# A change to a kernel

A Trainium2 kernel in raw Bass. Each change is traced through the code before it is run; then its result is given, and at the end why.

## The inputs

From the reference program:

~~~python
kernel_name = 'mk_xattn_ffn_d2_seqx_r4_d12f69'
~~~

The reference program's inputs, by name, type and shape:

~~~text
x: float32 [8, 256, 512]
ctx_2048: float32 [8, 256, 512]
L0_xattn_time_decay: float32 [512]
L0_xattn_time_first: float32 [512]
L0_ffn_sw1: float32 [256, 512]
L0_ffn_swg: float32 [256, 512]
L0_ffn_sw2: float32 [512, 256]
L0_ffn_rw1: float32 [16, 256, 128]
L0_ffn_rwg: float32 [16, 256, 128]
L0_ffn_rw2: float32 [16, 128, 256]
L0_ffn_Wg: float32 [16, 512]
L0_ffn_Wdown: float32 [128, 512]
L0_ffn_Wup: float32 [512, 128]
L0_ffn_biases: float32 [16]
L1_xattn_Wh: float32 [4, 128, 128]
L1_xattn_wg_w: float32 [512, 512]
L1_xattn_wo_w: float32 [512, 512]
L1_xattn_gn_gamma: float32 [512]
L1_xattn_gn_beta: float32 [512]
L1_ffn_Wsh_up: float32 [2, 512, 256]
L1_ffn_Wsh_down: float32 [2, 256, 512]
L1_ffn_Wrt_up: float32 [16, 512, 256]
L1_ffn_Wrt_down: float32 [16, 256, 512]
L1_ffn_W_router: float32 [512, 16]
~~~

## The kernel

This version passes the check below. Parts that the changes do not touch are left out, as marked.

~~~python
from contextlib import ExitStack
import concourse.bass as bass
from concourse import mybir
F32 = mybir.dt.float32
F32R = mybir.dt.float32r
BF16 = mybir.dt.bfloat16
I32 = mybir.dt.int32
U32 = mybir.dt.uint32
ALU = mybir.AluOpType
ACT = mybir.ActivationFunctionType
AX_X = mybir.AxisListType.X
P = 128
B, S, D = 8, 256, 512
T = B * S
NT = T // P
GT = 4
GW = GT * P
NG = NT // GT
KD = D // P
LAT, HID, E0 = 128, 256, 16
TOP0 = 8
SCALE0 = 2.5
HJ = HID // P
E1 = 16
SLOTS = 2 * NT + E1 - 1
LN_EPS = 1e-5
NEVER = -1e38
class Ticks:
    def __init__(self, sem, base=0):
        self.sem, self.base, self.n = sem, base, 0
# ... lines 31 to 34 left out
def product(pe, out, w, x, first=True, last=True):
    pe.matmul(out, w[0], x[0], start=first, stop=False)
    pe.matmul(out, w[0], x[1], start=False, stop=False)
    return pe.matmul(out, w[1], x[0], start=False, stop=last)
def whole(ap):
    return ap.bitcast(F32)
class Memory:
    def __init__(self, nc, ctx):
        self.nc, self.ctx, self.sems = nc, ctx, []
    def sb(self, name, shape, dtype=F32):
        return self.ctx.enter_context(self.nc.sbuf_tensor(name, shape, dtype))
    def pair(self, name, shape):
        return self.sb(name + "_hi", shape, F32R), self.sb(name + "_lo", shape, F32R)
    def bank(self, name, dtype=F32):
        return self.ctx.enter_context(self.nc.psum_tensor(name, [P, 512], dtype))
    def sem(self, name):
        self.sems.append(self.ctx.enter_context(self.nc.semaphore(name)))
        return self.sems[-1]
def wait_count(eng, sem, count):
    if not isinstance(count, int) or count > 0:
        eng.wait_ge(sem, count)
# ... lines 56 to 64 left out
def mix_stage(nc, kept, io):
    C_DOWN, C_SGATE, C_SUP, C_ROUTE = 0, LAT, LAT + HID, LAT + 2 * HID
    C_ALL = C_ROUTE + P
# ... lines 68 to 73 left out
    with ExitStack() as ctx:
        mem = Memory(nc, ctx)
        sb, sem = mem.sb, mem.sem
        front = mem.pair("w_front", [P, KD, C_ALL])
        raw = sb("w_raw", [P, 2, C_ROUTE + E0])
        shared_down = mem.pair("w_shared_down", [P, HJ, D])
        bias = sb("gate_bias", [P, E0])
# ... lines 81 to 89 left out
        minus_half = sb("minus_half", [P, GT])
        ctx_t = sb("ctx_t", [P, KD, GW])
        stats = sb("stats", [P, 2, GT, 6])
        meanvar = sb("meanvar", [P, 2, GT, 2])
        vareps = sb("vareps", [P, 2, GT])
        rstd = sb("rstd", [P, 2, GT])
        minus_mean = sb("minus_mean", [P, 2, GT])
        offset = sb("minus_mean_rstd", [P, 2, GT])
        xn = [sb(f"xn_{which}", [P, GT, D]) for which in range(2)]
# ... lines 99 to 107 left out
        logit_t = sb("logit_t", [E0, GW])
# ... lines 109 to 122 left out
        norm_bank = turn_bank + y_bank
# ... lines 124 to 126 left out
        set_dve, set_pool, set_act = sem("set_by_dve"), sem("set_by_pool"), sem("set_by_act")
        stats_ready, meanvar_ready, rstd_ready, vareps_ready, offset_ready, normed, turned = (
            [sem(f"{name}_{which}") for which in range(2)]
            for name in ("stats_ready", "meanvar_ready", "rstd_ready", "vareps_ready", "offset_ready", "normed", "turned"))
# ... lines 131 to 134 left out
        hi_ready, lo_ready = sem("xnt_hi_ready"), sem("xnt_lo_ready")
# ... lines 136 to 152 left out
        def flat(ap):
            return ap.rearrange("p c t -> p (c t)")
# ... lines 155 to 454 left out
        def _(pe):
# ... lines 456 to 510 left out
            def rows(g):
                pe.wait_ge(w_lo_ready, KD + HJ)
                for i in range(GT):
                    if i == 0:
                        pe.wait_ge(read_act, act_read(g, HIDDEN))
                    if i == 1:
                        pe.wait_ge(read_dve, dve_read(g, HIDDEN + 1))
                    if i == 2:
                        pe.wait_ge(read_act, act_read(g, HIDDEN + 2))
                    if i == 3:
                        pe.wait_ge(read_dve, dve_read(g, HIDDEN + 3))
                    for j in range(HJ):
                        if i == 0:
                            pe.wait_ge(hidden_ready, g * HJ + j + 1)
                        done = product(pe, out_bank[(ROWS + i) % 4][:, :],
                                       [h[:, j, i * P:(i + 1) * P] for h in hidp], [w[:, j, :] for w in shared_down],
                                       first=(j == 0), last=(j == HJ - 1))
                    done.then_inc(filled, 1)
# ... lines 529 to 560 left out
    for sem in sems:
        pool.sem_clear(sem)
def latent_moe_stage(nc, kept, io):
    HALVES = NG * HJ
    C_UP, C_GATE, C_DOWN = 0, HID, 2 * HID
    C_ALL = 2 * HID + HJ * LAT
    SPLIT_LAG, DOWN_LAG = 2, 4
    with ExitStack() as ctx:
        mem = Memory(nc, ctx)
        sb, sem = mem.sb, mem.sem
        latp = mem.pair("latent_p", [P, T])
        raw = sb("expert_raw", [P, 2, C_ALL])
# ... lines 573 to 599 left out
        def _(sp):
# ... lines 601 to 609 left out
        def _(pool):
# ... lines 611 to 627 left out
        def _(act):
# ... lines 629 to 668 left out
        def _(dve):
# ... lines 670 to 706 left out
        def _(pe):
# ... lines 708 to 745 left out
class Split:
    def __init__(self, mem, name, parts, raw=None, loaded=None):
        self.parts = parts
        self.raw = raw if raw is not None else mem.sb(name + "_raw", [P, len(parts), max(p[3] for p in parts)])
        self.first_loaded, self.rest_loaded = loaded or (mem.sem(name + "_first_loaded"), mem.sem(name + "_rest_loaded"))
        self.hi_ready, self.lo_ready = mem.sem(name + "_hi_ready"), mem.sem(name + "_lo_ready")
    def raw_part(self, n):
        _, hi, _, width = self.parts[n]
        flat = self.raw[:, n, 0:width]
        return flat.rearrange("p (k e) -> p k e", k=hi.shape[1]) if len(hi.shape) == 3 else flat
    def load(self, eng):
        for n, (src, hi, _, width) in enumerate(self.parts):
            out = self.raw_part(n) if len(src.shape) == 3 and len(hi.shape) == 3 else self.raw[:, n, 0:width]
            eng.dma_start(out, src).then_inc(self.rest_loaded if n else self.first_loaded, 16)
    def on_scalar(self, act, parts):
        for n in parts:
            if n == 0:
                act.wait_ge(self.first_loaded, 16)
            if n == 1:
                act.wait_ge(self.rest_loaded, 16 * (len(self.parts) - 1))
            act.activation(self.parts[n][1], self.raw_part(n), ACT.Copy).then_inc(self.hi_ready, 1)
    def on_pool(self, pool, parts):
        for n in parts:
            _, hi, lo, _ = self.parts[n]
            pool.wait_ge(self.hi_ready, n + 1)
            pool.tensor_tensor(lo, self.raw_part(n), whole(hi), ALU.subtract).then_inc(self.lo_ready, 1)
    def on_vector(self, dve, parts):
        for n in parts:
            _, hi, lo, _ = self.parts[n]
            dve.wait_ge(self.hi_ready, n + 1)
            dve.tensor_tensor(lo, self.raw_part(n), whole(hi), ALU.subtract).then_inc(self.lo_ready, 1)
class Norm:
    def __init__(self, mem, name, eps, passed):
        self.eps, self.passed = eps, passed
        self.stats = mem.sb(name + "_stats", [P, GT, 6])
        self.meanvar = mem.sb(name + "_meanvar", [P, GT, 2])
        self.vareps = mem.sb(name + "_vareps", [P, GT])
        self.rstd = mem.sb(name + "_rstd", [P, GT])
        self.minus_half = mem.sb(name + "_minus_half", [P, GT])
        self.stats_ready, self.meanvar_ready = mem.sem(name + "_stats_ready"), mem.sem(name + "_meanvar_ready")
        self.half_set, self.vareps_ready = mem.sem(name + "_half_set"), mem.sem(name + "_vareps_ready")
        self.rstd_ready, self.normed = mem.sem(name + "_rstd_ready"), mem.sem(name + "_normed")
    def pool_start(self, pool):
        pool.memset(self.minus_half[:, :], -0.5).then_inc(self.half_set, 1)
        pool.wait_ge(self.half_set, 1)
    def on_pool(self, pool, n):
        wait_alone(pool, self.meanvar_ready, n * GT + GT, self.passed)
        pool.tensor_scalar(self.vareps[:, :], self.meanvar[:, :, 1], self.eps, None, ALU.add).then_inc(self.vareps_ready, 1)
        pool.wait_ge(self.vareps_ready, n + 1)
        wait_count(pool, self.normed, n * GT)
        pool.tensor_tensor(self.rstd[:, :], self.vareps[:, :], self.minus_half[:, :], ALU.pow).then_inc(self.rstd_ready, 1)
    def stats_on_vector(self, dve, n, i, row):
        dve.bn_stats(self.stats[:, i, :], row).then_inc(self.stats_ready, 1)
    def meanvar_on_vector(self, dve, n, meanwhile=None):
        for i in range(GT):
            wait_alone(dve, self.stats_ready, n * GT + i + 1, self.passed)
            dve.bn_aggr(self.meanvar[:, i, :], self.stats[:, i, :]).then_inc(self.meanvar_ready, 1)
        if meanwhile is not None:
            meanwhile()
        dve.wait_ge(self.rstd_ready, n + 1)
# ... lines 806 to 811 stand in the diff
        mem = Memory(nc, ctx)
        sb, sem = mem.sb, mem.sem
        w_up, w_head, w_gate = mem.pair("w_up0", [P, D]), mem.pair("w_head", [P, D]), mem.pair("w_ogate", [P, KD, D])
        split = Split(mem, "query_w",
                      [(io["wup_t"], w_up[0][:, :], w_up[1][:, :], D),
                       (io["heads"].rearrange("h p e -> p h e"), w_head[0][:, :], w_head[1][:, :], D)]
                      + [(io["wg"][k * P:(k + 1) * P, :], w_gate[0][:, k], w_gate[1][:, k], D) for k in range(KD)])
        norm = Norm(mem, "query_norm", LN_EPS, kept.passed)
        accp = mem.pair("accp", [P, GW])
        xn = sb("xn2", [P, GT, D])
# ... lines 822 to 826 left out
        row_filled, row_added = sem("row_filled"), sem("row_added")
        turned, hi_ready, lo_ready = sem("turned2"), sem("xn2t_hi"), sem("xn2t_lo")
# ... lines 829 to 833 left out
        def _(pool):
# ... lines 835 to 843 left out
        def _(sp):
# ... lines 845 to 849 left out
        def _(act):
# ... lines 851 to 877 left out
        def _(dve):
# ... lines 879 to 904 left out
        def _(pe):
# ... lines 906 to 945 left out
def attention_stage(nc, kept, io):
    H2 = S // 2
    MASKED = S + H2
    with ExitStack() as ctx:
        mem = Memory(nc, ctx)
        sb, sem = mem.sb, mem.sem
# ... lines 952 to 979 left out
        def _(sp):
# ... lines 981 to 985 left out
        def _(pool):
# ... lines 987 to 999 left out
        def _(act):
# ... lines 1001 to 1051 left out
        def _(dve):
# ... lines 1053 to 1111 left out
        def _(pe):
# ... lines 1113 to 1153 left out
def load_shared(eng, kept, io):
    first, rest = kept.shared_loaded
    eng.dma_start(kept.shared_raw[:, 0, 0:KD * E1].rearrange("p (k e) -> p k e", k=KD),
                  io["w_router"].rearrange("(k p) e -> p k e", p=P)).then_inc(first, 16)
    for k in range(KD):
        eng.dma_start(kept.shared_raw[:, 1 + k, :], io["wsh_up"][k * P:(k + 1) * P, :]).then_inc(rest, 16)
    for j in range(2 * HID // P):
        eng.dma_start(kept.shared_raw[:, 1 + KD + j, :], io["wsh_down"][j * P:(j + 1) * P, :]).then_inc(rest, 16)
def output_stage(nc, kept, io):
    GN_EPS = 1e-3
    with ExitStack() as ctx:
        mem = Memory(nc, ctx)
        sb, sem = mem.sb, mem.sem
# ... lines 1167 to 1172 stand in the diff
        z = sb("z", [P, 2, GW])
# ... lines 1174 to 1177 left out
        turned, y_read, z_ready, z_hi, z_lo = sem("turned4"), sem("y_read"), sem("z_ready"), sem("z_hi"), sem("z_lo")
        row_filled, row_added = sem("row4_filled"), sem("row4_added")
# ... lines 1180 to 1183 left out
        def _(pool):
            norm.pool_start(pool)
            norm.on_pool(pool, 0)
            split.on_pool(pool, range(len(split.parts)))
# ... lines 1188 to 1197 stand in the diff
            split.on_scalar(act, range(len(split.parts)))
            act.wait_ge(small_loaded, 16)
            def scaled(g, c):
                n = g * KD + c
                act.wait_ge(turned, n + 1)
                wait_count(act, z_ready, n - 1)
                act.activation(yt[:, c % 2], turn_bank[c][:, :], ACT.Identity, scale=gamma_beta[:, 0, c:c + 1],
                               bias=gamma_beta[:, 1, c:c + 1]).then_inc(y_read, 1)
            def hi_part(g, slot, c):
# ... lines 1207 to 1209 left out
                act.activation(zp[slot][0][:, c], z[:, c % 2], ACT.Copy).then_inc(z_hi, 1)
            def gated(g, slot):
# ... lines 1212 to 1214 left out
                    hi_part(g, slot, c - 1)
# ... lines 1216 to 1221 stand in the diff
                for i in range(GT):
                    norm.stats_on_vector(dve, g, i, out_row(g, i))
                norm.meanvar_on_vector(dve, g, meanwhile)
                wait_count(dve, turned, g * KD)
# ... lines 1226 to 1232 left out
            def lo_part(g, slot, c):
                dve.wait_ge(z_hi, g * KD + c + 1)
                dve.tensor_tensor(zp[slot][1][:, c], z[:, c % 2], whole(zp[slot][0][:, c]), ALU.subtract).then_inc(z_lo, 1)
            def norms_and_gated(g, slot):
                if g + 1 < NG:
                    norms(g + 1, meanwhile=lambda: gate(g, 0))
                else:
                    gate(g, 0)
                for c in range(1, KD):
# ... lines 1242 to 1258 stand in the diff
                for c in range(KD):
                    wait_count(pe, y_read, (g - 1) * KD + c + 1)
                    for i in range(GT):
                        if c == 0:
                            pe.wait_ge(norm.normed, g * GT + i + 1)
                        done = pe.transpose(turn_bank[c][:, i * P:(i + 1) * P], yn[:, i, c * P:(c + 1) * P], kept.ident[:, :])
                    done.then_inc(turned, 1)
            def rows(g):
                pe.wait_ge(split.lo_ready, KD)
                for i in range(GT):
                    wait_count(pe, row_added, g * GT - GT + i + 1)
                    for k in range(KD):
                        if i == 0:
                            pe.wait_ge(z_lo, g * KD + k + 1)
                        done = product(pe, row_bank[i][:, :], [x[:, k, i * P:(i + 1) * P] for x in zp[g % 2]],
                                       [w[:, k] for w in w_out], first=(k == 0), last=(k == KD - 1))
                    done.then_inc(row_filled, 1)
# ... lines 1276 to 1280 left out
def route_stage(nc, kept, io):
    NH = 2 * HID // P
    CU, CD = KD * HID, HJ * D
    RING, SETS, BEFORE, LAST = 4, 4, 2, NG - 1
    with ExitStack() as ctx:
        mem = Memory(nc, ctx)
# ... lines 1287 to 1293 stand in the diff
        top8, index8 = sb("top8_5", [P, NT, 8]), sb("index8", [P, NT, 8], U32)
        route_gate, route_row = sb("route_gate", [P, 2, NT]), sb("route_row", [P, 2, NT], I32)
        slot_token, slot_expert, slot_place = (sb(n, [P, SLOTS], I32) for n in ("slot_token", "slot_expert", "slot_place"))
        slot_limit = sb("slot_limit", [P, E1], I32)
        expert_no, slot_no, lane_no = sb("expert_no", [P, E1]), sb("slot_no", [P, SLOTS]), sb("lane_no", [P, P])
        tile_ends, tile_no, row_no = sb("tile_ends", [P, NT + 1]), sb("tile_no", [P, NT]), sb("row_no", [P, 1])
# ... lines 1300 to 1350 stand in the diff
        member_ready, counted, ids_hot, ids_filled = sem("member_ready"), sem("counted"), sem("ids_hot"), sem("ids_filled")
# ... lines 1352 to 1364 left out
        def flat(ap):
            return ap.rearrange("p a b -> p (a b)")
        def turned_x(part, g, cols):
            if g < BEFORE:
                return xnt_early[g][part][:, :, cols]
# ... lines 1370 to 1382 stand in the diff
                    sp.wait_ge(logit_filled, g + 1)
                    sp.wait_ge(up_filled, (g + 1) * NH)
                if e == RING:
                    sp.wait_ge(planned, 1)
                if e >= RING:
                    last = sp.value_load(slot_limit[0:1, e - RING:e - RING + 1], min_val=1, max_val=SLOTS)
                    sp.wait_ge(y_ready, last)
# ... lines 1390 to 1396 left out
                sp.dma_start(out[:, j, :], kept.x[:, j, :]).then_inc(out_stored, 16)
# ... lines 1398 to 1418 stand in the diff
                    (tile_no[:, :], [[1, NT]], 0, 0), (row_no[:, :], [[1, 1]], 0, 1)):
# ... lines 1420 to 1422 left out
            pool.memset(all_ones[:, :], 1.0).then_inc(set_pool, 1)
            pool.wait_ge(set_pool, 1)
            pool.memset(keep[:, :, 0:1], 0.0)
# ... lines 1426 to 1436 stand in the diff
                pool.indirect_dma_start(rows[:, s % 2, :], None, kept.xn_dram,
# ... lines 1438 to 1444 left out
            for stored in row_stored[0] + row_stored[1]:
                pool.wait_ge(stored, 16 * NG // 2)
# ... lines 1447 to 1449 left out
            pool.wait_ge(y_stored[0], 16 * ((SLOTS + 1) // 2))
            pool.wait_ge(y_stored[1], 16 * (SLOTS // 2))
            for j in range(NT):
                fetch_back(j)
# ... lines 1454 to 1479 stand in the diff
                wait_count(act, hid_lo, n - 1)
                act.activation(hid[:, j % 2], up_bank[j % 2][:, :], ACT.Gelu).then_inc(gelu_ready, 1)
                act.wait_ge(gelu_ready, n + 1)
                if j == 0:
                    wait_count(act, row_filled, g * GT)
                act.activation(hidp[0][:, j], hid[:, j % 2], ACT.Copy).then_inc(hid_hi, 1)
# ... lines 1486 to 1493 left out
            def up_weights(s, i):
# ... lines 1495 to 1498 left out
                act.activation(w_slot[i], w_ring[:, bass.ds(place, 1), 0:CU].rearrange("p o m -> p (o m)"), ACT.Copy
                               ).then_inc(w_copied, 1)
            def hidden_and_store(s, i, more=True):
                if more:
# ... lines 1503 to 1535 stand in the diff
            hidden_and_store(1, 1)
            with act.Fori(1, SLOTS // 2) as pair:
                s = 2 * pair
                hidden_and_store(s, 0)
# ... lines 1540 to 1556 stand in the diff
                    dve.tensor_tensor(turned_x(1, g, tile_cols(i)), by_chunk(norm_bank[i][:, :]),
                                      whole(turned_x(0, g, tile_cols(i))), ALU.subtract).then_inc(lo_ready, 1)
            def split_hidden(g, chunks):
                for j in chunks:
                    dve.wait_ge(hid_hi, g * NH + j + 1)
                    dve.tensor_tensor(hidp[1][:, j], hid[:, j % 2], whole(hidp[0][:, j]), ALU.subtract).then_inc(hid_lo, 1)
            def add_rows(g, tiles):
                for i in tiles:
                    row = kept.x[:, g * GT + i, :]
                    dve.wait_ge(row_filled, g * GT + i + 1)
                    dve.tensor_tensor(row, row, row_bank[i % 2][:, :], ALU.add).then_inc(row_added, 1)
# ... lines 1568 to 1570 left out
            def along(ap, n, axis):
                shape = list(ap.shape)
# ... lines 1573 to 1579 stand in the diff
                    dve.wait_ge(plan, last - (g + 1) * GT + 1 + j)
                    found = step.tick(dve.max_index(index8[:, j], top8[:, j], logits[:, j]))
                return found
            def shift():
                peak = top8[:, :, 0]
                dve.tensor_tensor(route_gate[:, :, :], top8[:, :, 0:2].rearrange("p j c -> p c j"), along(peak, 2, 1),
                                  ALU.subtract).then_inc(shifted, 1)
                dve.tensor_tensor(logits[:, :, :], logits[:, :, :], along(peak, E1, 2), ALU.subtract).then_inc(shifted, 1)
            def weigh():
                dve.wait_ge(exped, 2)
                on(dve.tensor_reduce(total_exp[:, :], probs[:, :, :], AX_X, ALU.add))
                on(dve.reciprocal(total_exp[:, :], total_exp[:, :]))
                on(dve.tensor_tensor(route_gate[:, :, :], route_gate[:, :, :], along(total_exp[:, :], 2, 1), ALU.mult))
            def members(g, found):
                part = slice(g * GT, (g + 1) * GT)
                dve.wait_ge(plan, found)
                on(dve.tensor_copy(choice[:, :, part], index8[:, part, 0:2].rearrange("p j c -> p c j")))
                on(dve.tensor_tensor(picked[:, :, part], along(along(expert_no[:, :], GT, 1), 2, 1),
                                     along(choice[:, :, part], E1, 3), ALU.is_equal))
                dve.tensor_tensor(member[:, part], picked[:, 0, part], picked[:, 1, part], ALU.add).then_inc(member_ready, 1)
# ... lines 1600 to 1649 left out
            def result(s, i):
                dve.wait_ge(y_filled, s + 1)
                stored = (s - i) * 8
                wait_count(dve, y_stored[i], stored)
                dve.tensor_copy(y[:, i, :], row_bank[i][:, :]).then_inc(y_ready, 1)
            def combine(tiles):
                for j in tiles:
                    i, row = j % SETS, kept.x[:, j, :]
                    dve.wait_ge(row_added, j + 1)
                    dve.wait_ge(picks_fetched[i], (j // SETS) * 32 + 32)
                    dve.scalar_tensor_tensor(row, picks[:, i, 0, :], route_gate[:, 0, j:j + 1], row,
                                             ALU.mult, ALU.add).then_inc(half, 1)
# ... lines 1662 to 1679 stand in the diff
            split_hidden(0, (3,))
            place()
            add_rows(0, (0, 1))
            dve.wait_ge(split.lo_ready, len(split.parts))
            number_lanes()
            add_rows(0, (2,))
            for stored in row_stored[0]:
                dve.wait_ge(stored, 16 * NG // 2)
# ... lines 1688 to 1692 left out
            on(dve.scalar_tensor_tensor(slot_token[:, :], plan_bank[:, SLOTS:2 * SLOTS], float(P), id_part[:, :],
                                        ALU.mult, ALU.add))
            dve.sem_inc(planned, 1)
            split_hidden(1, range(NH))
            shift()
# ... lines 1698 to 1704 stand in the diff
            turned_rows(3, 1)
            result(1, 1)
            with dve.Fori(1, SLOTS // 2 - 1) as pair:
# ... lines 1708 to 1712 left out
            turned_rows(SLOTS - 1, 0)
# ... lines 1714 to 1719 stand in the diff
                combine((1 + i,))
# ... lines 1721 to 1729 left out
        @block.tensor
# ... lines 1731 to 1759 stand in the diff
                    n = g * NH + j
                    wait_count(pe, gelu_ready, n - 1)
                    for k in range(KD):
                        done = product(pe, up_bank[j % 2][:, :], [w[:, k, j * P:(j + 1) * P] for w in w_up],
                                       [turned_x(part, g, slice(0, GW))[:, k] for part in range(2)],
                                       first=(k == 0), last=(k == KD - 1))
                    done.then_inc(up_filled, 1)
            def down_part(g, tiles=range(GT)):
                pe.wait_ge(split.lo_ready, len(split.parts))
                for i in tiles:
                    wait_count(pe, row_added, g * GT + i - 1)
                    for j in range(NH):
                        if i == 0:
                            pe.wait_ge(hid_lo, g * NH + j + 1)
                        done = product(pe, row_bank[i % 2][:, :], [h[:, j, i * P:(i + 1) * P] for h in hidp],
                                       [w[:, j] for w in w_down], first=(j == 0), last=(j == NH - 1))
# ... lines 1776 to 1782 stand in the diff
                          ).then_inc(counted, 1)
# ... lines 1784 to 1824 left out
                    down(s - 1, 1 - i, place_of(s - 1))
# ... lines 1826 to 1849 stand in the diff
            down_part(1, (1,))
# ... lines 1851 to 1868 left out
def build(nc, io):
    kept = Kept()
    with ExitStack() as ctx:
        mem = Memory(nc, ctx)
        kept.gate_dram = nc.dram_tensor("gate_scratch", [E0, T], F32).ap()
        kept.xn_dram = nc.dram_tensor("xn_scratch", [T, D], F32).ap()
        kept.y_dram = nc.dram_tensor("y_scratch", [SLOTS * P, D], F32).ap()
        kept.passed = mem.sem("passed")
        kept.x = mem.sb("x_rows", [P, NT, D])
        kept.ident = mem.sb("ident", [P, P])
        kept.ones = mem.sb("ones", [P, P])
        with ExitStack() as latent_ctx:
# ... lines 1881 to 1883 left out
            with ExitStack() as att_ctx:
# ... lines 1885 to 1887 left out
                kept.head_raw, kept.ctx_raw = att.sb("head_raw", [P, D]), att.sb("ctx_raw", [P, T])
                kept.head_loaded, kept.ctx_loaded = att.sem("head_loaded"), att.sem("first_ctx_loaded")
                query_stage(nc, kept, io)
# ... lines 1891 to 1905 stand in the diff
    import numpy as np
# ... lines 1907 to 1910 left out
    turned = table.transpose(2, 0, 1)
# ... lines 1912 to 1914 left out
    def rows(x):
        return np.ascontiguousarray(x)
# ... lines 1917 to 1945 left out
    arrays, io = {}, {}
    for name, a in layouts(inputs).items():
        arrays["in_" + name] = a
        io[name] = nc.dram_tensor("in_" + name, a.shape, mybir.dt.from_np(a.dtype), kind="ExternalInput").ap()
# ... lines 1950 to 1953 left out
~~~

## The check

Each version is built for the chip and then run in the instruction-level simulator with its race detector on. The run must end, and the outputs must be finite and agree with the reference within bounds. A version can fail by a data race, a semaphore race, a deadlock, NaN or inf, wrong values, a read of memory that it has not written, or a refusal by the build. The simulator fills memory that was never written with NaN and refuses most reads of bytes that still belong to an earlier tile.

## Change 1, to the kernel above

~~~diff
--- before.py
+++ after.py
@@ -806,6 +806,42 @@
     def rows_on_vector(self, dve, i, row, out):
         dve.tensor_scalar(out, row, self.meanvar[:, i, 0:1], self.rstd[:, i:i + 1],
                           ALU.subtract, ALU.mult).then_inc(self.normed, 1)
+class RouterNorm:
+    def __init__(self, mem):
+        self.stats, self.meanvar = mem.sb("route_stats", [P, NT, 6]), mem.sb("route_meanvar", [P, NT, 2])
+        self.vareps, self.minus_mean, self.minus_half, self.rstd, self.offset = (mem.sb("route_" + n, [P, NT]) for n in (
+            "vareps", "minus_mean", "minus_half", "rstd", "offset"))
+        self.rows = mem.sb("route_rows_even", [P, GT, D])
+        self.stats_ready, self.meanvar_ready = mem.sem("route_stats_ready"), mem.sem("route_meanvar_ready")
+        self.half_set, self.vareps_ready = mem.sem("route_half_set"), mem.sem("route_vareps_ready")
+        self.rstd_ready, self.offset_ready = mem.sem("route_rstd_ready"), mem.sem("route_offset_ready")
+        self.normed = [mem.sem(f"route_normed{g}") for g in range(NG)]
+        self.row_stored = [[mem.sem(f"row5_stored{b}_{i}") for i in range(GT)] for b in range(2)]
+    def stats_on_vector(self, dve, x, tiles):
+        for n in tiles:
+            dve.bn_stats(self.stats[:, n, :], x[:, n, :]).then_inc(self.stats_ready, 1)
+    def means_on_vector(self, dve, g):
+        for n in range(g * GT, (g + 1) * GT):
+            dve.wait_ge(self.stats_ready, n + 1)
+            dve.bn_aggr(self.meanvar[:, n, :], self.stats[:, n, :]).then_inc(self.meanvar_ready, 1)
+    def pool_start(self, pool):
+        pool.memset(self.minus_half[:, :], -0.5).then_inc(self.half_set, 1)
+        pool.wait_ge(self.half_set, 1)
+    def factors_on_pool(self, pool, g):
+        part = slice(g * GT, (g + 1) * GT)
+        pool.wait_ge(self.meanvar_ready, g * GT + GT)
+        pool.tensor_scalar(self.vareps[:, part], self.meanvar[:, part, 1], LN_EPS, None, ALU.add).then_inc(self.vareps_ready, 1)
+        pool.tensor_scalar(self.minus_mean[:, part], self.meanvar[:, part, 0], -1.0, None, ALU.mult).then_inc(self.vareps_ready, 1)
+        pool.wait_ge(self.vareps_ready, 2 * g + 2)
+        pool.tensor_tensor(self.rstd[:, part], self.vareps[:, part], self.minus_half[:, part], ALU.pow).then_inc(self.rstd_ready, 1)
+        pool.wait_ge(self.rstd_ready, g + 1)
+        pool.tensor_tensor(self.offset[:, part], self.minus_mean[:, part], self.rstd[:, part], ALU.mult).then_inc(self.offset_ready, 1)
+    def row_on_scalar(self, act, x, n, out):
+        act.activation(out, x[:, n, :], ACT.Identity, scale=self.rstd[:, n:n + 1], bias=self.offset[:, n:n + 1]
+                       ).then_inc(self.normed[n // GT], 1)
+    def row_on_vector(self, dve, x, n, out):
+        dve.tensor_scalar(out, x[:, n, :], self.meanvar[:, n, 0:1], self.rstd[:, n:n + 1],
+                          ALU.subtract, ALU.mult).then_inc(self.normed[n // GT], 1)
 def query_stage(nc, kept, io):
     FILLS = 2 * KD
     with ExitStack() as ctx:
@@ -1167,6 +1203,7 @@
         w_out = mem.pair("w_out", [P, KD, D])
         split = Split(mem, "out_w", [(io["wo"][k * P:(k + 1) * P, :], w_out[0][:, k], w_out[1][:, k], D) for k in range(KD)])
         norm = Norm(mem, "out_norm", GN_EPS, kept.passed)
+        shared, router = kept.shared_split, kept.router_norm
         gamma_beta = sb("gamma_beta", [P, 2, KD])
         yn = sb("yn", [P, GT, D])
         yt = sb("yt", [P, 2, GW])
@@ -1188,10 +1225,19 @@
             norm.on_pool(pool, 1)
             with pool.Fori(2, NG) as g:
                 norm.on_pool(pool, g)
+            router.pool_start(pool)
+            router.factors_on_pool(pool, 0)
+            shared.on_pool(pool, range(3))
+            router.factors_on_pool(pool, 1)
+            shared.on_pool(pool, range(3, 1 + KD))
+            router.factors_on_pool(pool, 2)
         @block.sync
         def _(sp):
             split.load(sp)
             load_shared(sp, kept, io)
+            for i in range(GT):
+                sp.wait_ge(router.normed[0], i + 1)
+                sp.dma_start(kept.xn_dram[i * P:(i + 1) * P, :], router.rows[:, i, :]).then_inc(router.row_stored[0][i], 16)
         @block.scalar
         def _(act):
             act.dma_start(gamma_beta[:, :, :], io["gamma_beta"]).then_inc(small_loaded, 16)
@@ -1216,6 +1262,11 @@
                 hi_part(g, slot, KD - 1)
             for g in range(NG):
                 gated(g, g % 2)
+            act.wait_ge(norm.normed, NT)
+            shared.on_scalar(act, range(len(shared.parts)))
+            act.wait_ge(router.offset_ready, 1)
+            for i in range(GT):
+                router.row_on_scalar(act, kept.x, i, router.rows[:, i, :])
         @block.vector
         def _(dve):
             def norms(g, meanwhile=None):
@@ -1242,17 +1293,35 @@
                     gate(g, c)
                     lo_part(g, slot, c - 1)
                 lo_part(g, slot, KD - 1)
-            def rows(g):
-                for i in range(GT):
+            def rows(g, tiles=range(GT)):
+                for i in tiles:
                     row = kept.x[:, g * GT + i, :]
                     dve.wait_ge(row_filled, g * GT + i + 1)
                     dve.tensor_tensor(row, row, row_bank[i][:, :], ALU.add).then_inc(row_added, 1)
+            def router_stats(first, last):
+                dve.wait_ge(row_added, last + 1)
+                router.stats_on_vector(dve, kept.x, range(first, last + 1))
             norms(0)
             norms_and_gated(0, 0)
-            for g in range(1, NG):
+            for g in range(1, NG - 1):
                 norms_and_gated(g, g % 2)
                 rows(g - 1)
-            rows(NG - 1)
+            norms_and_gated(NG - 1, 1)
+            rows(NG - 2, range(3))
+            router_stats(0, 3)
+            router.means_on_vector(dve, 0)
+            rows(NG - 2, (3,))
+            router_stats(4, 6)
+            rows(NG - 1, (0,))
+            router_stats(7, 8)
+            router.means_on_vector(dve, 1)
+            rows(NG - 1, (1,))
+            router_stats(9, 11)
+            router.means_on_vector(dve, 2)
+            rows(NG - 1, (2,))
+            router_stats(12, 13)
+            rows(NG - 1, (3,))
+            dve.wait_ge(row_added, NT)
         @block.tensor
         def _(pe):
             def turns(g):
@@ -1287,7 +1356,6 @@
         sb, sem = mem.sb, mem.sem
         w_up, w_down, w_route, xnt_late, hid = kept.w_shup, kept.w_shdown, kept.w_route, kept.xnt_late, kept.hid
         hidp = mem.pair("hid5p", [P, NH, GW])
-        logit_t = sb("logit5_t", [E1, GW])
         logits = sb("logits5", [P, NT, E1])
         probs = sb("probs5", [P, NT, E1])
         total_exp = sb("total_exp", [P, NT])
@@ -1300,51 +1368,37 @@
         keep = sb("keep", [P, E1, NT])
         before_me, all_ones = sb("before_me", [P, P], BF16), sb("all_ones", [P, P], BF16)
         choice = sb("choice", [P, 2, NT])
-        picked = sb("picked", [P, 2, NT, E1])
+        picked, wide = kept.picked, kept.wide
         member = sb("member", [P, NT, E1], BF16)
         counts = sb("counts", [P, E1, NT])
         base = sb("base", [P, NT, E1])
-        wide = sb("wide", [P, SLOTS, E1])
         tiles, slot_end, slot_start = sb("tiles5", [P, E1]), sb("slot_end", [P, E1]), sb("slot_start", [P, E1])
         slot_of, slot_high = sb("slot_of", [P, SLOTS]), sb("slot_high", [P, SLOTS])
         rank, first, skip, lane = (sb(n, [P, 2, NT]) for n in ("rank", "first_slot", "skip_slots", "lane"))
         id_part = sb("id_part", [P, SLOTS])
-        stats, meanvar = sb("route_stats", [P, NT, 6]), sb("route_meanvar", [P, NT, 2])
-        vareps, minus_mean, minus_half, rstd, offset = (sb("route_" + n, [P, NT]) for n in (
-            "vareps", "minus_mean", "minus_half", "rstd", "offset"))
-        split = Split(mem, "shared_w",
-                      [(io["w_router"].rearrange("(k p) e -> p k e", p=P), w_route[0][:, :, 0:E1],
-                        w_route[1][:, :, 0:E1], KD * E1)]
-                      + [(io["wsh_up"][k * P:(k + 1) * P, :], w_up[0][:, k], w_up[1][:, k], D) for k in range(KD)]
-                      + [(io["wsh_down"][j * P:(j + 1) * P, :], w_down[0][:, j], w_down[1][:, j], D) for j in range(NH)],
-                      raw=kept.shared_raw, loaded=kept.shared_loaded)
+        split, router = kept.shared_split, kept.router_norm
+        row_stored = router.row_stored
         with ExitStack() as early_ctx:
             early = Memory(nc, early_ctx)
             xnt_early = [early.pair(f"xn3t_early{g}", [P, KD, GW]) for g in range(BEFORE)]
-            xn = early.sb("xn3", [P, 2, GT, D])
+            xn = [router.rows, early.sb("xn3_odd", [P, GT, D])]
         w_ring = sb("w_ring", [P, RING, CU + CD])
-        rows = sb("slot_rows", [P, 2, D])
         xt = [sb(f"slot_xt{i}", [P, KD, P]) for i in range(2)]
         mid_t = [sb(f"slot_mid_t{i}", [P, HJ, P]) for i in range(2)]
-        y = sb("slot_y", [P, 2, D])
+        rows, y = router.rows[:, 0:2], router.rows[:, 2:4]
         w_slot = [hid[:, :, :].rearrange("p n t -> p (n t)"), sb("slot_w_up", [P, CU])[:, :]]
         picks = kept.picks
         lane_hot = split.raw[:, 0:4, :].rearrange("p n m -> p (n m)").bitcast(BF16).rearrange("p (c j l) -> p c j l", c=2, j=NT)
-        slot_ids = xn[:, 0].rearrange("p n d -> p (n d)")[:, 0:2 * NT * SLOTS].bitcast(BF16).rearrange(
+        slot_ids = xn[1][:, :, :].rearrange("p n d -> p (n d)")[:, 0:2 * NT * SLOTS].bitcast(BF16).rearrange(
             "p (c j h s) -> p c j h s", c=2, j=NT, h=2)
         turn_bank = [mem.bank(f"turn5{i}") for i in range(2)]
         logit_bank, plan_bank = mem.bank("logit5"), mem.bank("plan5")
         up_bank = [mem.bank(f"up5{i}") for i in range(2)]
         row_bank = [mem.bank(f"row5{i}") for i in range(2)]
         norm_bank = turn_bank + row_bank
-        set_pool, pad_set = sem("set5_pool"), sem("pad5_set")
-        stats_ready, meanvar_ready, half_set = sem("route_stats_ready"), sem("route_meanvar_ready"), sem("route_half_set")
-        vareps_ready, rstd_ready, offset_ready = sem("route_vareps_ready"), sem("route_rstd_ready"), sem("route_offset_ready")
-        normed = sem("route_normed")
-        row_stored = [[sem(f"row5_stored{b}_{i}") for i in range(GT)] for b in range(2)]
+        set_pool = sem("set5_pool")
         turned, hi_ready, lo_ready = sem("turned5"), sem("xn3t_hi"), sem("xn3t_lo")
         logit_filled, logit_read = sem("logit_filled"), sem("logit_read")
-        logit_turned, logits_ready = sem("logit_turned"), sem("logits_ready")
         up_filled, gelu_ready, hid_hi, hid_lo = sem("up5_filled"), sem("gelu_ready"), sem("hid5_hi"), sem("hid5_lo")
         row_filled, row_added = sem("row5_filled"), sem("row5_added")
         shifted, exped, plan = sem("shifted"), sem("exped"), sem("plan_steps")
@@ -1370,13 +1424,15 @@
             return xnt_late[part][:, :, slice((g - BEFORE) * GW + cols.start, (g - BEFORE) * GW + cols.stop)]
         def tile_cols(i):
             return slice(i * P, (i + 1) * P)
+        def filled_logits(g):
+            return (logit_bank, plan_bank)[g % 2][:, 0:GT * E1].rearrange("p (i e) -> p i e", i=GT)
         @block.sync
         def _(sp):
             out_rows = kept.xn_dram.rearrange("(n p) d -> p n d", p=P)
-            for g in range(NG):
-                for i in range(GT):
-                    sp.wait_ge(normed, g * GT + i + 1)
-                    sp.dma_start(out_rows[:, g * GT + i, :], xn[:, g % 2, i, :]).then_inc(row_stored[g % 2][i], 16)
+            for g in range(1, NG):
+                for i in range(GT):
+                    sp.wait_ge(router.normed[g], i + 1)
+                    sp.dma_start(out_rows[:, g * GT + i, :], xn[g % 2][:, i, :]).then_inc(row_stored[g % 2][i], 16)
             for e in range(E1):
                 if e < RING and e % (RING // BEFORE) == 0:
                     g = e // (RING // BEFORE)
@@ -1398,21 +1454,6 @@
             sp.wait_ge(out_stored, 16 * NT)
         @block.gpsimd
         def _(pool):
-            def norm_factors(g):
-                part = slice(g * GT, (g + 1) * GT)
-                pool.wait_ge(meanvar_ready, g * GT + GT)
-                pool.tensor_scalar(vareps[:, part], meanvar[:, part, 1], LN_EPS, None, ALU.add).then_inc(vareps_ready, 1)
-                pool.tensor_scalar(minus_mean[:, part], meanvar[:, part, 0], -1.0, None, ALU.mult).then_inc(vareps_ready, 1)
-                pool.wait_ge(vareps_ready, 2 * g + 2)
-                pool.tensor_tensor(rstd[:, part], vareps[:, part], minus_half[:, part], ALU.pow).then_inc(rstd_ready, 1)
-                pool.wait_ge(rstd_ready, g + 1)
-                pool.tensor_tensor(offset[:, part], minus_mean[:, part], rstd[:, part], ALU.mult).then_inc(offset_ready, 1)
-            pool.memset(minus_half[:, :], -0.5).then_inc(half_set, 1)
-            for part in w_route:
-                pool.memset(part[:, :, E1:P].bitcast(F32), 0.0).then_inc(pad_set, 1)
-            pool.wait_ge(half_set, 1)
-            norm_factors(0)
-            split.on_pool(pool, range(1))
             for tile, pattern, base_value, per_partition in (
                     (expert_no[:, :], [[1, E1]], 0, 0), (slot_no[:, :], [[1, SLOTS]], 0, 0),
                     (lane_no[:, :], [[1, P]], 0, 0), (tile_ends[:, :], [[P, NT + 1]], 0, 0),
@@ -1426,11 +1467,7 @@
             pool.memset(tile_ends[:, 0:1], -1.0)
             pool.affine_select(out=before_me[:, :], in_=kept.ones[:, :], pattern=[[1, P]], compare_op=ALU.is_gt,
                                fill=0.0, base=0, channel_multiplier=-1).then_inc(set_pool, 1)
-            norm_factors(1)
-            split.on_pool(pool, range(1, 3))
-            norm_factors(2)
-            split.on_pool(pool, range(3, 1 + KD))
-            norm_factors(3)
+            router.factors_on_pool(pool, NG - 1)
             split.on_pool(pool, range(1 + KD, len(split.parts)))
             def fetch(s):
                 wait_count(pool, row_turned, s - 1)
@@ -1454,26 +1491,15 @@
         @block.scalar
         def _(act):
             def normed_x(g):
-                act.wait_ge(offset_ready, g + 1)
-                for i in range(GT):
-                    n = g * GT + i
-                    if g >= 2:
-                        act.wait_ge(turned, n - 2 * GT + 1)
-                        act.wait_ge(row_stored[g % 2][i], 16)
-                    act.activation(xn[:, g % 2, i, :], kept.x[:, n, :], ACT.Identity, scale=rstd[:, n:n + 1],
-                                   bias=offset[:, n:n + 1]).then_inc(normed, 1)
+                act.wait_ge(router.offset_ready, g + 1)
+                for i in range(GT):
+                    act.wait_ge(turned, (g - 2) * GT + i + 1)
+                    act.wait_ge(row_stored[g % 2][i], 16)
+                    router.row_on_scalar(act, kept.x, g * GT + i, xn[g % 2][:, i, :])
             def high_x(g):
                 for i in range(GT):
                     act.wait_ge(turned, g * GT + i + 1)
                     act.activation(turned_x(0, g, tile_cols(i)), by_chunk(norm_bank[i][:, :]), ACT.Copy).then_inc(hi_ready, 1)
-            def logits_copy(g):
-                act.wait_ge(logit_filled, g + 1)
-                wait_count(act, logit_turned, g)
-                act.activation(logit_t[:, :], logit_bank[0:E1, :], ACT.Copy).then_inc(logit_read, 1)
-            def turned_logits(g):
-                act.wait_ge(logit_turned, g + 1)
-                act.activation(flat(logits[:, g * GT:(g + 1) * GT, :]), plan_bank[:, g * GT * E1:(g + 1) * GT * E1], ACT.Copy
-                               ).then_inc(logits_ready, 1)
             def gelu(g, j):
                 n = g * NH + j
                 act.wait_ge(up_filled, n + 1)
@@ -1503,33 +1529,19 @@
                     up_weights(s + 1, 1 - i)
                 hidden(s, i)
                 store(s - 1, 1 - i)
-            split.on_scalar(act, range(len(split.parts)))
-            normed_x(0)
-            normed_x(1)
             high_x(0)
             normed_x(2)
             high_x(1)
             normed_x(3)
-            logits_copy(0)
             high_x(2)
-            turned_logits(0)
-            logits_copy(1)
             high_x(3)
-            turned_logits(1)
-            logits_copy(2)
-            turned_logits(2)
-            gelu(0, 0)
-            logits_copy(3)
-            turned_logits(3)
-            for j in range(1, NH):
-                gelu(0, j)
-            for j in range(NH):
-                gelu(1, j)
-            act.wait_ge(shifted, 2)
-            act.activation(flat(probs[:, :, :]), flat(logits[:, :, :]), ACT.Exp).then_inc(exped, 1)
-            act.activation(flat(route_gate[:, :, :]), flat(route_gate[:, :, :]), ACT.Exp).then_inc(exped, 1)
+            for g in range(BEFORE):
+                for j in range(NH):
+                    gelu(g, j)
             act.wait_ge(planned, 1)
             act.wait_ge(hid_lo, BEFORE * NH)
+            for stored in row_stored[1]:
+                act.wait_ge(stored, 16 * NG // 2)
             up_weights(0, 0)
             up_weights(1, 1)
             hidden(0, 0)
@@ -1540,17 +1552,18 @@
                 hidden_and_store(s + 1, 1)
             hidden_and_store(SLOTS - 1, 0, more=False)
             store(SLOTS - 1, 0)
+            act.wait_ge(shifted, 2)
+            act.activation(flat(probs[:, :, :]), flat(logits[:, :, :]), ACT.Exp).then_inc(exped, 1)
+            act.activation(flat(route_gate[:, :, :]), flat(route_gate[:, :, :]), ACT.Exp).then_inc(exped, 1)
             for g in range(BEFORE, NG):
                 for j in range(NH):
                     gelu(g, j)
         @block.vector
         def _(dve):
-            def x_stats(g):
-                for n in range(g * GT, (g + 1) * GT):
-                    dve.bn_stats(stats[:, n, :], kept.x[:, n, :]).then_inc(stats_ready, 1)
-                for n in range(g * GT, (g + 1) * GT):
-                    dve.wait_ge(stats_ready, n + 1)
-                    dve.bn_aggr(meanvar[:, n, :], stats[:, n, :]).then_inc(meanvar_ready, 1)
+            def normed_x(g):
+                dve.wait_ge(router.rstd_ready, g + 1)
+                for i in range(GT):
+                    router.row_on_vector(dve, kept.x, g * GT + i, xn[g % 2][:, i, :])
             def low_x(g):
                 for i in range(GT):
                     dve.wait_ge(hi_ready, g * GT + i + 1)
@@ -1573,7 +1586,9 @@
                 shape.insert(axis, n)
                 return ap.unsqueeze(axis).to_broadcast(shape)
             def best(g):
-                dve.wait_ge(logits_ready, g + 1)
+                dve.wait_ge(logit_filled, g + 1)
+                dve.tensor_copy(logits[:, g * GT:(g + 1) * GT, :], filled_logits(g)).then_inc(logit_read, 1)
+                dve.wait_ge(logit_read, g + 1)
                 for j in range(g * GT, (g + 1) * GT):
                     last = step.tick(dve.max(top8[:, j], logits[:, j]))
                 for j in range(g * GT, (g + 1) * GT):
@@ -1662,18 +1677,18 @@
                     dve.wait_ge(half, j + 1)
                     dve.scalar_tensor_tensor(row, picks[:, i, 1, :], route_gate[:, 1, j:j + 1], row,
                                              ALU.mult, ALU.add).then_inc(added, 1)
-            for g in range(NG):
-                x_stats(g)
+            router.stats_on_vector(dve, kept.x, range(NT - 2, NT))
+            router.means_on_vector(dve, NG - 1)
+            normed_x(1)
             low_x(0)
             low_x(1)
+            members(0, best(0))
             low_x(2)
-            members(0, best(0))
+            members(1, best(1))
             low_x(3)
-            members(1, best(1))
             members(2, best(2))
-            split_hidden(0, (0,))
             members(3, best(3))
-            split_hidden(0, (1,))
+            split_hidden(0, (0, 1))
             plan_rows()
             split_hidden(0, (2,))
             plan_tiles()
@@ -1698,7 +1713,6 @@
             add_rows(1, (0,))
             turned_rows(0, 0)
             add_rows(1, (1,))
-            weigh()
             turned_rows(1, 1)
             turned_rows(2, 0)
             result(0, 0)
@@ -1714,6 +1728,7 @@
             for s in range(SLOTS - 3, SLOTS):
                 result(s, s % 2)
             add_rows(1, (2, 3))
+            weigh()
             combine((0,))
             for i in range(GT):
                 split_hidden(2, (i,))
@@ -1731,29 +1746,20 @@
         def _(pe):
             def x_turns(g):
                 for i in range(GT):
-                    pe.wait_ge(normed, g * GT + i + 1)
+                    pe.wait_ge(router.normed[g], i + 1)
                     wait_count(pe, lo_ready, (g - 1) * GT + i + 1)
                     for c in range(KD):
-                        done = pe.transpose(norm_bank[i][:, c * P:(c + 1) * P], xn[:, g % 2, i, c * P:(c + 1) * P],
+                        done = pe.transpose(norm_bank[i][:, c * P:(c + 1) * P], xn[g % 2][:, i, c * P:(c + 1) * P],
                                             kept.ident[:, :])
                     done.then_inc(turned, 1)
             def logits_part(g):
-                pe.wait_ge(lo_ready, g * GT + GT)
-                pe.wait_ge(split.lo_ready, 1)
-                pe.wait_ge(pad_set, 2)
-                wait_count(pe, logit_read, g)
-                for k in range(KD):
-                    done = product(pe, logit_bank[:, :], [w[:, k] for w in w_route],
-                                   [turned_x(part, g, slice(0, GW))[:, k] for part in range(2)],
-                                   first=(k == 0), last=(k == KD - 1))
+                wait_count(pe, logit_read, g - 1)
+                for i in range(GT):
+                    pe.wait_ge(lo_ready, g * GT + i + 1)
+                    for k in range(KD):
+                        done = product(pe, filled_logits(g)[:, i], [turned_x(part, g, tile_cols(i))[:, k] for part in range(2)],
+                                       [w[:, k] for w in w_route], first=(k == 0), last=(k == KD - 1))
                 done.then_inc(logit_filled, 1)
-            def turn_logits(g):
-                pe.wait_ge(logit_read, g + 1)
-                for i in range(GT):
-                    n = g * GT + i
-                    done = pe.transpose(plan_bank[:, n * E1:(n + 1) * E1], logit_t[:, i * P:(i + 1) * P],
-                                        kept.ident[0:E1, 0:E1])
-                done.then_inc(logit_turned, 1)
             def up_part(g, chunks=range(NH)):
                 pe.wait_ge(split.lo_ready, 1 + KD)
                 for j in chunks:
@@ -1776,7 +1782,6 @@
                     done.then_inc(row_filled, 1)
             def count_members():
                 pe.wait_ge(member_ready, NG)
-                pe.wait_ge(logits_ready, NG)
                 pe.wait_ge(set_pool, 2)
                 pe.matmul(plan_bank[:, 0:NT * E1], before_me[:, :], flat(member[:, :, :]), start=True, stop=True)
                 pe.matmul(plan_bank[:, NT * E1:2 * NT * E1], all_ones[:, :], flat(member[:, :, :]), start=True, stop=True
@@ -1826,24 +1831,18 @@
             x_turns(0)
             x_turns(1)
             logits_part(0)
+            x_turns(2)
+            logits_part(1)
+            x_turns(3)
+            logits_part(2)
+            logits_part(3)
             up_part(0, (0,))
-            x_turns(2)
-            turn_logits(0)
-            logits_part(1)
-            up_part(0, (1,))
-            x_turns(3)
-            turn_logits(1)
-            logits_part(2)
-            turn_logits(2)
-            logits_part(3)
-            turn_logits(3)
-            up_part(0, (2,))
             count_members()
-            up_part(0, (3,))
+            up_part(0, (1, 2, 3))
             down_part(0)
-            up_part(1, (0, 1, 2))
+            up_part(1, (0,))
             sum_ids()
-            up_part(1, (3,))
+            up_part(1, (1, 2, 3))
             down_part(1, (0,))
             pe.wait_ge(planned, 1)
             turn(0, 0)
@@ -1891,15 +1890,26 @@
                 attention_stage(nc, kept, io)
         with ExitStack() as route_ctx:
             route = Memory(nc, route_ctx)
+            kept.w_route = route.pair("w_route", [P, KD, E1])
             kept.w_shup, kept.w_shdown = route.pair("w_shup", [P, KD, D]), route.pair("w_shdown", [P, KD, D])
             kept.xnt_late = route.pair("xn3t_late", [P, KD, T // 2])
             kept.hid = route.sb("hid5", [P, 2, GW])
-            kept.w_route = route.pair("w_route", [P, KD, P])
+            kept.wide = route.sb("wide", [P, SLOTS, E1])
+            kept.picked = route.sb("picked", [P, 2, NT, E1])
             with ExitStack() as raw_ctx:
                 kept.shared_raw = Memory(nc, raw_ctx).sb("shared_w_raw", [P, 1 + 2 * KD, D])
             kept.picks = route.sb("picks", [P, 4, 2, D])
             kept.shared_rest = route.sb("shared_w_rest", [P, D])
             kept.shared_loaded = route.sem("shared_w_first_loaded"), route.sem("shared_w_rest_loaded")
+            kept.shared_split = Split(
+                route, "shared_w",
+                [(io["w_router"].rearrange("(k p) e -> p k e", p=P), kept.w_route[0][:, :, :], kept.w_route[1][:, :, :],
+                  KD * E1)]
+                + [(io["wsh_up"][k * P:(k + 1) * P, :], kept.w_shup[0][:, k], kept.w_shup[1][:, k], D) for k in range(KD)]
+                + [(io["wsh_down"][j * P:(j + 1) * P, :], kept.w_shdown[0][:, j], kept.w_shdown[1][:, j], D)
+                   for j in range(2 * HID // P)],
+                raw=kept.shared_raw, loaded=kept.shared_loaded)
+            kept.router_norm = RouterNorm(route)
             output_stage(nc, kept, io)
             route_stage(nc, kept, io)
 def decay_mask():
~~~

### Trace

1. The hunks, in order.
 - New `RouterNorm`: stats, factors, `route_rows_even` [P,4,512], semaphores, `normed[g]`, `row_stored[b][i]`.
 - `output_stage`: Pool computes factors 0 to 2 and the low parts of the shared weights. SP stores group 0, ACT makes the high parts and group 0 rows, and DVE interleaves adds with stats of tiles 0 to 13.
 - `route_stage` buffers: `logit_t` goes; `picked`, `wide` and `split` come from `kept`; `xn` becomes `[router.rows, xn3_odd]`; `rows` and `y` become views of `router.rows`; `slot_ids` moves from `xn[:, 0]` to `xn[1]`.
 - SP stores groups 1 to 3. Pool keeps factors 3 and the last low parts. ACT loses the logit copies, and its Exps move after the slot loop.
 - DVE normalizes group 1, reads logits from PSUM, and runs `weigh()` later.
 - PE makes logits token-major in `logit_bank`/`plan_bank`, with a new order of parts.
 - `build`: allocations are reordered, `w_route` shrinks to E1 columns, and the split and router norm are built early.

2. Output stage, DVE. `rows(2, range(3))` brings `row_added` to 11, and `router_stats(0, 3)` waits for 4. `router_stats(4, 6)` waits 7, (7,8) waits 9 of 13, (9,11) waits 12 of 14, and (12,13) waits 14 of 15. The last wait is NT = 16. `means_on_vector(g)` needs `stats_ready` of 4, 8 and 12, with 4, 9 and 12 stats issued by then. The route stage adds tiles 14 and 15, reaching 16. No count is short.

3. Pool factors. `factors_on_pool(g)` waits `meanvar_ready` ≥ 4g+4 and `vareps_ready` ≥ 2g+2, each within reach. `shared.on_pool(range(3))` stands between factors 0 and 1 and waits `hi_ready` from ACT. ACT reaches `shared.on_scalar` after `norm.normed` ≥ 16 without needing factors, so no cycle forms. ACT's group 0 rows wait `offset_ready` ≥ 1, which follows adds and stats of tiles 0 to 3.

4. ACT writes `w_shup` in the output stage. Could those bytes overlap attention output still being read? ACT first passes `gated(3, 1)`, whose z copies follow the gates, and then `norm.normed` ≥ 16, which ends the norm reads. The memory map is partly left out, so a byte sum cannot be formed, nor can the bytes of `route_minus_half` be placed.

5. Logits on PE. `filled_logits(g)[:, i]` is [128,16] fp32, columns 16i to 16i+15 of one bank. The stationary operand is a [128,128] slice of x and the moving one is [128,16] of `w_route`. Each tile's start clears bits over the whole bank, but the earlier tile's group is already complete, and the Trainium skill says only the bits are cleared, not data. The groups are never open together.

 Bank reuse: g=2 waits `logit_read` ≥ 1, g=3 waits ≥ 2, and DVE increments after each copy. `count_members` overwrites `plan_bank` after `member_ready` ≥ 4, hence after the g=3 copy. No engine pair meets in a bank.
 The pad columns went with `pad_set`; its only printed wait was in the removed logits code.

6. Cycle check. DVE runs low 0, low 1, best 0, low 2, best 1, low 3, best 2, best 3. PE runs turns 0, 1, logits 0, turns 2, logits 1, turns 3, logits 2, 3. Turns 2 need `lo_ready` 8, which comes before best 0. Best 0 needs logits 0, issued before turns 2. Turns 3 need `lo_ready` 12, issued before best 1. Logits 3 need `logit_read` ≥ 2 from best 1.
 Then `split_hidden(0, (0, 1))` needs gelu chunk 1. PE issues that after `count_members`, which waits on members 3, issued earlier on DVE. `sum_ids` follows only up chunk (1,0), while DVE's `split_hidden(1)` follows `planned`; chunk n=5 needs only `gelu_ready` 4. No cycle appears.

7. Late Exps. ACT waits `shifted` ≥ 2 after the slots, and DVE's `shift()` precedes the slots. `weigh()` waits `exped` 2 and stands before `combine`, the reader of `route_gate`. Closed.

8. The xn buffers. Rows of group 2 go into `router.rows[:, i]` after `turned` ≥ i+1 and `row_stored[0][i]` ≥ 16: the PE reads and the group 0 store are over. Group 3 goes into `xn[1][:, i]` after `turned` ≥ 5+i and `row_stored[1][i]` ≥ 16, the group 1 store. Each `row_stored[b][i]` ends at 32 = `16 * NG // 2`.

9. Aliasing after `early_ctx` closes, taking allocations in order. `xnt_early` is two pairs of 8 KiB buffers, 32 KiB in all, and `w_ring` is 4·2048·4 = 32 KiB over the same bytes, guarded by `logit_filled` and `up_filled`. `xn3_odd` then holds 8192 bytes. Over it come the `xt` pair (0 to 4096), the `mid_t` pair (4096 to 6144) and `w_slot[1]` (6144 to 10240). The last is written by ACT in `up_weights(1, 1)`; the new loop `for stored in row_stored[1]: act.wait_ge(stored, 16 * NG // 2)` covers the group 3 store of row 3.
 `rows` is fetched by Pool; its printed loop `for stored in row_stored[0] + row_stored[1]` waits both sets to 32, but the exact line of the first fetch is left out.

10. `slot_ids` is a view of `xn[1]`: 2·16·47 = 1504 words, bytes 0 to 6016, thus tiles i = 0, 1 and most of 2. SP still reads those rows for group 3: `sp.dma_start(out_rows[:, g * GT + i, :], xn[g % 2][:, i, :]).then_inc(row_stored[g % 2][i], 16)`. Which wait holds the `slot_ids` writer until those reads finish?
 DVE's guard is unchanged: `for stored in row_stored[0]: dve.wait_ge(stored, 16 * NG // 2)`. It matched the old place, `xn[:, 0]`. Set 0 counts groups 0 and 2, in `router.rows`, which no longer holds `slot_ids`. Groups 1 and 3 count on set 1.

11. Could another chain order it? ACT's `normed_x(3)` waits set 1 only at 16, the group 1 store. ACT's new wait at 32 stands after `act.wait_ge(planned, 1)`, and DVE raises `planned` after the ids are summed from `slot_ids`. Pool's wait on set 1 follows `split.on_pool(...)`, and what DVE takes from Pool here, `split.lo_ready`, comes earlier. PE's `turned` = 16 closes PE's reads but not the DMA's. SP issues the `w_ring` loads after the stores, yet issue is not completion: the Trainium skill says DMA completion is not FIFO per issuing engine, and only the full 16 shows that the data has moved.
 The writing lines lie in the left-out part after the set 0 wait, before the `slot_token` operation. On the printed lines, nothing before them waits for set 1 at 32.

12. Weighing. Counts, logit banks and queue order close. The unordered pair is the DVE write of `slot_ids` against SP's group 3 store reading `xn3_odd` tiles 0 to 2. The store is issued much earlier, so its values may well come out right, but the order is only timing, which a race detector reports. No earlier certain fault was found; unseen space limits and left-out lines are the remaining doubt. The forecast is a data race on `xn[1]`.

Verdict before the run: it fails with a data race (chance of passing: 13 in 100).

### Result

The version failed with a data race.

~~~text
RaceCondition: Single-core race (core 0)
READ(expert_no) without proper synchronization with prior op WRITE(expert_no) which is Pool instruction #234, but this READ is only synchronized with Pool instructions through #233.
Prior Instruction I-6071 :  PL Iota out=[dt.float32@expert_no_set:[[16, 128], [1, 16]]] pattern=[[1, 16]] base=0 channel_multiplier=0 
Current Instruction I-6809 : DVE TensorTensor wait:S[plan_steps]>=9 out=[dt.float32@picked_set:[[512, 128], [256, 2], [1, 64]]] in=[dt.float32@expert_no_set:[[16, 128], [0, 2], [0, 4], [1, 16]], dt.float32@choice_set:[[32, 128], [16, 2], [1, 4], [0, 16]]] op=AluOpType.is_equal  update:S[plan_steps]++1
~~~

## Trying a fix

The DVE `is_equal` in `members` reads `expert_no`, written by Pool Iota #234. DVE is ordered with Pool only through #233; its own `plan_steps` wait at 9 covers `choice`. Before the change, `norm_factors(1)` followed the iotas, so its row and transpose chain reached `low_x(1)` before `members(0, best(0))`. The change put factors 0 to 2 in the output stage and only factors 3 after the iotas; groups 0 and 1 now reach `members` first. DVE needs a direct wait on `set_pool` at 2, raised by the `before_me` select behind every printed set-up write; one wait serves all groups. The same slip, a lost guard, is in steps 10 and 11: `slot_ids` on `xn[1]` needs `row_stored[1]` at 32. Set 0 stays.

~~~diff
--- before.py
+++ after.py
@@ -1683,4 +1683,5 @@
             low_x(0)
             low_x(1)
+            dve.wait_ge(set_pool, 2)
             members(0, best(0))
             low_x(2)
@@ -1699,5 +1700,5 @@
             number_lanes()
             add_rows(0, (2,))
-            for stored in row_stored[0]:
+            for stored in row_stored[0] + row_stored[1]:
                 dve.wait_ge(stored, 16 * NG // 2)
             number_slots()
~~~

The Pool set-up writes wait for no DVE work of this stage, so `set_pool` reaches 2 and orders the iotas before every `members` call. The group 3 stores need only work issued before this wait, so the wider `row_stored` wait at 32 closes the `slot_ids` race without a cycle. No space is added. The remaining risk is a third hidden race among the reused `router.rows`, `xn3_odd` and kept buffers, whose guards partly lie in left-out lines. Chance of passing: 77 in 100.

The patched version passed the check.

The run confirms that the `set_pool` wait clears the reported race and that no fault the check can find remains; the patched version was not run on a chip. It cures the fault and keeps the change. Count 1 already lies behind the Iotas in Pool's order, so the read of `expert_no` alone does not need count 2. The text before the run names groups 0 and 1, but only `members(0, best(0))` had lost its cover. `members(1, best(1))` follows `low_x(2)`, which needs `high_x(2)`; on ACT that follows `normed_x(3)`, whose wait for `offset_ready` 4 is behind the Iotas. The widened `row_stored` wait was not tested alone, so it is not proven necessary, and its place before the `slot_ids` writes rests on left-out lines.

## Why change 1 failed

The deciding rule, from the message and the overview page of the Trainium skill: engines are unsynchronized, so a cross-engine read needs a semaphore that covers the write. Among what protected these lines before were ACT's `normed_x(1)`, which waited for `offset_ready` 2 ahead of `high_x(0)`, and `low_x(2)`, which `members(0, best(0))` then followed; no printed wait was there for the Iota outputs themselves.

A chip could be harmed: nothing stops DVE from reading stale bytes, though timing may hide it.

The trace in hindsight. Right outcome by a wrong cause: steps 10 to 12 chose `slot_ids`, while the message names `expert_no`. Step 12 is too narrow where it says "The unordered pair is the DVE write of `slot_ids`", which is not the pair reported. Its counts and logit banks are not contradicted by the runs, and "No earlier certain fault was found" reports a search that missed this one: the read of `expert_no` comes before `slot_ids` is written. Steps 3 and 6 checked cycles and never asked who had ordered the Iota outputs.

The `slot_ids` doubt rested partly on left-out writer lines, and the failing run stopped earlier, so it is not shown. The patched version waits for both sets at 32, so its pass does not tell whether the set 0 wait alone would have failed. That run found no deadlock in step 6's order.

To carry over. When a change moves an instruction that increments a semaphore ahead of other writes on its engine, list the readers that were ordered behind those writes only through that increment, and find the wait that covers each one now.
